# A change to a kernel

A Trainium2 kernel in Tile. Each change is traced through the code before it is run; then its result is given, and at the end why.

## The inputs

From the reference program:

~~~python
kernel_name = 'mk_gps_d2_gnn_r16_e8e491'
~~~

The reference program's inputs, by name, type and shape:

~~~text
x: float32 [625, 512]
src: int32 [10000]
dst: int32 [10000]
edge_type_2: int32 [10000]
L0_gnn_basis1: float32 [30, 512, 512]
L0_gnn_att1: float32 [2, 30]
L0_gnn_gate_w1: float32 [2, 512, 1]
L0_gnn_root1: float32 [512, 512]
L0_gnn_bias1: float32 [512]
L0_gnn_basis2: float32 [30, 512, 512]
L0_gnn_att2: float32 [2, 30]
L0_gnn_gate_w2: float32 [2, 512, 1]
L0_gnn_root2: float32 [512, 512]
L0_gnn_bias2: float32 [512]
L0_mix_kqv_w: float32 [512, 1536]
L0_mix_kqv_b: float32 [1536]
L0_mix_proj_w: float32 [512, 512]
L0_mix_proj_b: float32 [512]
L0_mix_n1_g: float32 [512]
L0_mix_n1_b: float32 [512]
L0_mix_n2_g: float32 [512]
L0_mix_n2_b: float32 [512]
L0_mix_mlp_w1: float32 [512, 512]
L0_mix_mlp_b1: float32 [512]
L0_mix_mlp_w2: float32 [512, 512]
L0_mix_mlp_b2: float32 [512]
L0_mix_w: float32 [256, 512]
L0_ffn_router_w: float32 [64, 512]
L0_ffn_w1: float32 [128, 512]
L0_ffn_b1: float32 [128]
L0_ffn_w2: float32 [512, 128]
L0_ffn_b2: float32 [512]
L1_gnn_norm1_g: float32 [512]
L1_gnn_norm1_b: float32 [512]
L1_gnn_norm2_g: float32 [512]
L1_gnn_norm2_b: float32 [512]
L1_gnn_W_conv: float32 [512, 512]
L1_gnn_b_conv: float32 [512]
L1_gnn_Wq: float32 [512, 512]
L1_gnn_Wk: float32 [512, 512]
L1_gnn_Wv: float32 [512, 512]
L1_gnn_Wo: float32 [512, 512]
L1_gnn_proj: float32 [256, 64]
L1_mix_w_qkv: float32 [1536, 512]
L1_mix_w_proj: float32 [512, 512]
L1_mix_b_proj: float32 [512]
L1_ffn_Wg: float32 [512, 8]
L1_ffn_bg: float32 [8]
L1_ffn_W1: float32 [8, 512, 2048]
L1_ffn_b1: float32 [8, 2048]
L1_ffn_W2: float32 [8, 2048, 512]
L1_ffn_b2: float32 [8, 512]
~~~

## The kernel

This version passes the check below. Parts that the changes do not touch are left out, as marked.

~~~python
from contextlib import ExitStack
import numpy as np
import concourse.bass as bass
import concourse.tile as tile
from concourse import mybir
from concourse.bass import ds
from concourse._compat import with_exitstack
F32 = mybir.dt.float32
F32R = mybir.dt.float32r
F16 = mybir.dt.float16
BF16 = mybir.dt.bfloat16
I32 = mybir.dt.int32
U32 = mybir.dt.uint32
AF = mybir.ActivationFunctionType
OP = mybir.AluOpType
AX = mybir.AxisListType
PSUM = bass.MemoryType.PSUM
N, D = 625, 512
TP, NT = 125, 5
FC, FW = 4, 628
HALF = 314
E = 10000
EP, ET = 125, 80
NB, NR = 30, 2
# ... lines 25 to 32 stand in the diff
    V, S, G, T, Q = nc.vector, nc.scalar, nc.gpsimd, nc.tensor, nc.sync
    def dump(name, ap):
        if dbg is not None:
            dbg(tc, name, ap)
    cp = ctx.enter_context(tc.tile_pool(name="cp", bufs=1))
    big = ctx.enter_context(tc.tile_pool(name="big", bufs=1))
    sm = ctx.enter_context(tc.tile_pool(name="sm", bufs=2))
# ... lines 40 to 59 stand in the diff
    tri = cp.tile([128, 128], BF16, name="tri")
# ... lines 61 to 68 stand in the diff
        Q.dma_start(t, I[name])
        return t
    def rowbias(name, tag="rb", src=None, bufs=1):
        a = I[name] if src is None else src
# ... lines 73 to 96 stand in the diff
        V.tensor_scalar_add(ve, var, eps)
        V.tensor_single_scalar(t.bitcast(I32), ve.bitcast(I32), 1, op=OP.arith_shift_right)
        V.tensor_scalar(y.bitcast(I32), t.bitcast(I32), -1.0, float(0x5F3759DF), op0=OP.mult, op1=OP.add)
        V.tensor_scalar_mul(vh, ve, -0.5)
        for _ in range(3):
            V.tensor_tensor(t, y, y, op=OP.mult)
            V.tensor_tensor(t, t, vh, op=OP.mult)
            V.scalar_tensor_tensor(y, t, 1.5, y, op0=OP.add, op1=OP.mult)
        return y
    def layernorm(src, eps, dst):
        mv = sm.tile([TP, NT, 2], F32, name="ln_mv", tag="ln_mv")
        for t in range(NT):
            st = sm.tile([TP, 6], F32, name="ln_st", tag="ln_st")
            V.bn_stats(st, src[:, t])
            V.bn_aggr(mv[:, t], st)
        rs = rsqrt(mv[:, :, 1], eps, TP, NT)
        for t in range(NT):
            V.tensor_scalar(dst[:, t], src[:, t], mv[:, t, 0:1], rs[:, t : t + 1],
                            op0=OP.subtract, op1=OP.mult)
    def pad(t):
        V.memset(f32(t)[:, :, N:FW], 0.0)
# ... lines 118 to 127 stand in the diff
            pad(hi)
            pad(lo)
        if full is not None:
            pad(full)
        for t in range(NT):
            ps = ps1("tp").rearrange("p (c n) -> p c n", c=FC)
# ... lines 134 to 142 left out
    def mm_fm(ps, pairs, m, first=True, last=True):
# ... lines 144 to 153 left out
    def mm_tm(ps, pairs, t, ncols=512):
        n = len(pairs)
        for i, ((xh, xl), (wh, wl)) in enumerate(pairs):
            for c in range(FC):
                sl = slice(TP * t, TP * t + TP)
                seq = [(xh, wh), (xh, wl), (xl, wh)]
                for j, (x, w) in enumerate(seq):
# ... lines 161 to 163 left out
        return ps[:, :, :HALF]
    def h2(ap):
        return ap.rearrange("p (h n) -> p h n", h=2)
# ... lines 167 to 179 stand in the diff
    kqvb = colbias("L0_mix_kqv_b_c", 8)
    mb1 = colbias("L0_mix_mlp_b1")
    fb1 = colbias("L0_ffn_b1", 1)
# ... lines 183 to 187 left out
    for ly in (1, 2):
        a = I[f"L0_gnn_att{ly}"]
        t = cp.tile([128, NR, NB], F32, name=f"att{ly}")
        Q.dma_start(t, bass.AP(tensor=a.tensor, offset=a.offset, ap=[[0, 128], [NB, NR], [1, NB]]))
        b = cp.tile([120, 144], F32, name=f"attbd{ly}")
        V.memset(b, 0.0)
        for r in range(NR):
            for ic in range(4):
                k = 16 + r * 64 + ic * 16
                Q.dma_start(b[ic * NB : ic * NB + NB, k : k + 1], a[r].rearrange("(b o) -> b o", o=1))
        att[ly] = (t, b)
    xn_t = ftile("xn")
# ... lines 200 to 206 stand in the diff
        def carve(p, shape, dt, at=None):
            n = -(-int(np.prod(shape)) * (4 if dt in (F32, I32) else 2) // 4)
            o = off[0] if at is None else at
            if at is None:
                off[0] += n
            t = base[:p, o : o + n]
            t = t if dt == F32 else t.bitcast(dt)
# ... lines 214 to 220 stand in the diff
        G.iota(io10, pattern=[[1, NKEY]], base=0, channel_multiplier=0,
               allow_small_or_imprecise_dtypes=True)
        ioS = carve(128, [NS], F32)
        G.iota(ioS, pattern=[[1, NS]], base=0, channel_multiplier=0,
               allow_small_or_imprecise_dtypes=True)
        io128 = carve(128, [128], F16)
        G.iota(io128, pattern=[[1, 128]], base=0, channel_multiplier=0,
               allow_small_or_imprecise_dtypes=True)
        it = carve(EP, [ET], F32)
        V.tensor_scalar(it, srcf, float(TP), None, op0=OP.is_ge)
# ... lines 231 to 238 left out
        V.scalar_tensor_tensor(key, tyf, float(NT), it, op0=OP.mult, op1=OP.add)
        oh = carve(EP, [ET, NKEY], BF16)
        V.tensor_tensor(oh, key.rearrange("p (t o) -> p t o", o=1).broadcast_to([EP, ET, NKEY]),
                        io10[:EP].rearrange("p (o k) -> p o k", o=1).broadcast_to([EP, ET, NKEY]),
                        op=OP.is_equal)
        pt = ps1("ab_tot")
        for k in range(NKEY):
# ... lines 246 to 251 stand in the diff
                        op=OP.mult)
        rk = ps2("ab_rank")
        hw = ET * NKEY // 2
        ohf = oh.rearrange("p t k -> p (t k)")
        pvf = pv.rearrange("p t k -> p (t k)")
        for h in range(2):
            T.matmul(rk[:EP, h, :hw], tri[:EP, :EP], ohf[:, hw * h : hw * h + hw], start=True, stop=False)
            T.matmul(rk[:EP, h, :hw], onesb[:ET, :EP], pvf[:, hw * h : hw * h + hw], start=False, stop=True)
        prod = carve(EP, [ET, NKEY], F32, at=0)
# ... lines 261 to 267 stand in the diff
        cm = carve(128, [1], F32)
# ... lines 269 to 282 stand in the diff
               allow_small_or_imprecise_dtypes=True)
        pk = carve(EP, [2 * ET], F16)
        pkv = pk.rearrange("p (t a) -> p t a", a=2)
# ... lines 286 to 297 left out
        for k in range(NKEY):
# ... lines 299 to 311 left out
            dst = AT[r][:TP, :, TP * i : TP * i + TP]
# ... lines 313 to 321 left out
    def dense_adjacency():
        iof = sm.tile([128, N], F32, name="iof", tag="T", bufs=3)
        G.iota(iof, pattern=[[1, N]], base=0, channel_multiplier=0, allow_small_or_imprecise_dtypes=True)
# ... lines 325 to 327 left out
        def count(part, row, col, r, dst):
# ... lines 329 to 331 left out
            with tc.For_i(0, ET) as t:
                ei = sm.tile([EP, 3], I32, name="dn_i", tag="rb", bufs=1)
# ... lines 334 to 349 left out
            Q.dma_start(dst, o)
        for part in range(NT):
            for r in range(NR):
                count(part, "dst", "src", r, ATf[r][part])
            count(part, "src", "dst", None, ASf[part])
    dump("AT0", f32(AT[0][:TP]))
    dump("AT1", f32(AT[1][:TP]))
    def mix0():
        lnx = ftile("lnx")
        layernorm(xn, eps3, tm(lnx))
        hT = (fm(ftile("hT_hi", F32R)), fm(ftile("hT_lo", F32R)))
        pad(hT[0])
        pad(hT[1])
        for c in range(FC):
            ps = ps2("tp2")
            for t in range(NT):
                b, q = divmod(t, 4)
                T.transpose(ps[:, b, TP * q : TP * q + TP], tm(lnx)[:, t, 128 * c : 128 * c + 128], ident[:TP, :TP])
            full = sm.tile([128, N], F32, name="hfull", tag="T", bufs=3)
            for b, (lo, hi) in enumerate(((0, 500), (500, 625))):
# ... lines 370 to 384 stand in the diff
            W = load_w(I["L0_mix_kqv_w"][:, 512 * off : 512 * off + 512], "kqv%d" % off)
            xh, xl = fm(ftile(which + "T_hi", F32R)), fm(ftile(which + "T_lo", F32R))
            pxd = ps1(which + "_xd")
            for m in range(FC):
                ps = ps2(which + "T")
                mm_fm(ps, [(W, hT)], m)
                b = kqvb[:, 4 * off + m : 4 * off + m + 1]
                S.activation(h2(xh[:, m]), v2(ps), AF.Identity, bias=b)
                V.scalar_tensor_tensor(h2(xl[:, m]), v2(ps), b, h2(f32(xh[:, m])), op0=OP.add, op1=OP.subtract)
                sq = sm.tile([128, FW], F32, name="sq", tag="T", bufs=3)
                S.activation(h2(sq), v2(ps), AF.Square, bias=b)
                for t in range(NT):
                    T.matmul(pxd[:TP, 2 * t : 2 * t + 2], sq[:, TP * t : TP * t + TP], half_c,
                             start=m == 0 and t == 0, stop=m == FC - 1, skip_group_check=True)
# ... lines 399 to 405 stand in the diff
        kph, kpl = kp_t[:, 0], kp_t[:, 1]
        for t, ps, nx in feature_side("k", 0):
# ... lines 408 to 414 stand in the diff
            e = sm.tile([TP, 256], F32, name="kpe", tag="U", bufs=2)
            S.activation(e, ps[:TP, :256], AF.Exp, bias=nx)
            pt = ps1("qpT").rearrange("p (m n) -> p m n", m=4)
            for m in range(2):
                T.transpose(pt[:, m, :TP], e[:, 128 * m : 128 * m + 128], ident[:TP, :TP])
            sl = slice(TP * t, TP * t + TP)
            S.copy(qph[:, :, sl], pt[:, :2, :TP])
            V.tensor_tensor(qpl[:, :, sl], pt[:, :2, :TP], f32(qph[:, :, sl]), op=OP.subtract)
        VW = 514
        vh = ftile("v_hi", F32R)[:TP, : NT * VW].rearrange("p (t d) -> p t d", t=NT)
        vl = ftile("v_lo", F32R)[:TP, : NT * VW].rearrange("p (t d) -> p t d", t=NT)
        V.memset(f32(vh[:, :, 0:2]), 1.0)
        V.memset(f32(vl[:, :, 0:2]), 0.0)
# ... lines 428 to 434 stand in the diff
            S.copy(vh[:, t, 2:], vf)
            G.tensor_tensor(vl[:, t, 2:], vf, f32(vh[:, t, 2:]), op=OP.subtract)
        kv_t = ftile("kv", F32R)[:, : 4 * VW].rearrange("p (a m n) -> p a m n", a=2, m=2)
# ... lines 438 to 452 left out
        for t in range(NT):
# ... lines 454 to 461 left out
            V.tensor_scalar(den, ps[:TP, 0, 0:1], 1.0 / 256, 1e-8, op0=OP.mult, op1=OP.add)
            V.reciprocal(den, den)
            V.tensor_scalar(y[:, t, :256], ps[:TP, 0, 2:258], 1.0 / 256, den, op0=OP.mult, op1=OP.mult)
            V.tensor_scalar(y[:, t, 256:], ps[:TP, 1, :256], 1.0 / 256, den, op0=OP.mult, op1=OP.mult)
        yT = to_fm(y, "yT")
        W = load_w(I["L0_mix_proj_w"], "proj")
# ... lines 468 to 474 stand in the diff
            G.tensor_tensor(y2[:, t], y2[:, t], f32(vl[:, t, 2:]), op=OP.add)
        lny = ftile("lny")
        layernorm(y2, eps3, tm(lny))
        yT = (fm(ftile("h2T_hi", F32R)), fm(ftile("h2T_lo", F32R)))
        pad(yT[0])
        pad(yT[1])
        for c in range(FC):
            ps = ps2("tp2")
            for t in range(NT):
                b, q = divmod(t, 4)
                T.transpose(ps[:, b, TP * q : TP * q + TP], tm(lny)[:, t, 128 * c : 128 * c + 128], ident[:TP, :TP])
            full = sm.tile([128, N], F32, name="hfull", tag="T", bufs=3)
            for b, (lo, hi) in enumerate(((0, 500), (500, 625))):
# ... lines 488 to 494 stand in the diff
            ps = ps2("mlp1")
            mm_fm(ps, [(W, yT)], m)
# ... lines 497 to 507 stand in the diff
            Q.dma_start(xr, I["x"][TP * t : TP * t + TP])
# ... lines 509 to 543 stand in the diff
        gs = sm.tile([2, FW], F32, name=name + "_s", tag="T", bufs=3)
        S.activation(h2(gs), ps[:2, :, :HALF], AF.Sigmoid)
        pt = ps1(name + "_t")
        for t in range(NT):
            T.transpose(pt[:TP, 2 * t : 2 * t + 2], gs[:, TP * t : TP * t + TP], ident[:2, :2])
        g = sm.tile([TP, NT, NR], F32, name=name, tag="gate")
# ... lines 550 to 552 left out
    for ly in (1, 2):
        raw = sm.tile([128, FC, NR], F32, name="gwraw", tag="gwraw")
# ... lines 555 to 559 left out
    def gate_stationary(ly):
        wt = wtile("gate", F32R)
# ... lines 562 to 579 left out
    def aggregate(ysrc, g, r, ly):
# ... lines 581 to 587 left out
        for m in range(FC):
            ps = ps2("z")
            ms = slice(128 * m, 128 * m + 128)
            for t in range(NT):
                for j, y in enumerate((yh, yl)):
                    for h in range(2):
                        T.matmul(ps[:, h, :HALF], y[:, t, ms], AT[r][:TP, t, HALF * h : HALF * h + HALF],
                                 start=t == 0 and j == 0, stop=t == NT - 1 and j == 1)
# ... lines 596 to 621 stand in the diff
        V.tensor_tensor(hT[1][:, m], h1T[:, m], f32(hT[0][:, m]), op=OP.subtract)
    h1 = tm(ftile("h1"))
    for t in range(NT):
        ps = ps1("h1t")
        for c in range(FC):
            T.transpose(ps[:TP, 128 * c : 128 * c + 128], h1T[:, c, TP * t : TP * t + TP], ident)
        S.copy(h1[:, t], ps[:TP])
    dump("h1", h1)
    g = gates(gate_stationary(2), hT, "gate2")
# ... lines 631 to 646 stand in the diff
    dump("x1", x1)
    def ffn0(x1):
# ... lines 649 to 661 stand in the diff
        ps = ps2("rt")
        mm_fm(ps, [((hv[0][:, 0], hv[1][:, 0]), xT)], 0)
        lg = sm.tile([64, FW], F32, name="lg", tag="T", bufs=3)
        S.copy(h2(lg), ps[:64, :, :HALF])
        ps = ps2("f0")
        mm_fm(ps, [((hv[0][:, 1], hv[1][:, 1]), xT)], 0)
        full = sm.tile([128, FW], F32, name="f0full", tag="T", bufs=3)
        S.activation(h2(full), v2(ps), AF.Gelu, bias=fb1)
# ... lines 670 to 677 left out
        pr, oh, mk, pm, io64, _ = r3
        ptv = pt[:TP, :320].rearrange("p (t e) -> p t e", t=NT)
        mx = sm.tile([TP, NT], F32, name="mx", tag="mx")
        V.tensor_reduce(mx, ptv, axis=AX.X, op=OP.max)
        V.tensor_tensor(pr, ptv, mx.rearrange("p (t o) -> p t o", o=1).broadcast_to([TP, NT, 64]), op=OP.subtract)
        S.activation(pr, pr, AF.Exp)
        V.tensor_reduce(mx, pr, axis=AX.X, op=OP.add)
# ... lines 685 to 693 left out
        G.iota(io64, pattern=[[0, NT], [1, 64]], base=0, channel_multiplier=0, allow_small_or_imprecise_dtypes=True)
        V.tensor_tensor(oh, io64, ixf[:, :, 0:1].broadcast_to([TP, NT, 64]), op=OP.is_equal)
        V.tensor_tensor(mk, io64, ixf[:, :, 1:2].broadcast_to([TP, NT, 64]), op=OP.is_equal)
        V.tensor_tensor(mk, mk, oh, op=OP.add)
        mb = sm.tile([TP, NT, 64], BF16, name="mb", tag="T", bufs=3)
        V.tensor_copy(mb, mk)
        V.tensor_tensor(pm, pr, mk, op=OP.mult)
# ... lines 701 to 709 left out
        V.tensor_reduce(gk, pm, axis=AX.X, op=OP.add)
        b2 = rowbias("L0_ffn_b2")
        x2 = tm(ftile("x2"))
        for t in range(NT):
            ps = ps1("f0o")
            sl = slice(TP * t, TP * t + TP)
            for j, (a, b) in enumerate(((0, hi), (0, lo), (1, hi))):
                T.matmul(ps[:TP], ft[:, a, sl], b[:, 1024:1536], start=j == 0, stop=j == 2)
            V.tensor_tensor(x2[:, t], ps[:TP], b2, op=OP.add)
            V.scalar_tensor_tensor(x2[:, t], x2[:, t], gk[:, t : t + 1], x1[:, t], op0=OP.mult, op1=OP.add)
# ... lines 720 to 727 stand in the diff
        mv = ex.tile([128, FC, 2], F32, name=name + "_mv", tag="bn_mv", bufs=2)
        for c in range(FC):
            st = ex.tile([128, 2, 6], F32, name="bn_st", tag="bn_st", bufs=2)
            V.bn_stats(st[:, 0], src[:, c, :512])
            V.bn_stats(st[:, 1], src[:, c, 512:N])
            V.bn_aggr(mv[:, c], st)
        y = rsqrt(mv[:, :, 1], eps5, 128, FC)
# ... lines 735 to 754 stand in the diff
        for t in range(NT):
# ... lines 756 to 762 stand in the diff
        xbT = fm(ftile("xbT"))
        for c in range(FC):
            V.tensor_scalar(xbT[:, c, :N], full[:, c, :N], mv[:, c, 0:1], sc[:, c : c + 1], op0=OP.subtract, op1=OP.mult)
            S.activation(xbT[:, c, :N], xbT[:, c, :N], AF.Identity, bias=b1n[:, c : c + 1])
        xbh, xbl = tm(ftile("xb_hi", F32R)), tm(ftile("xb_lo", F32R))
# ... lines 768 to 787 left out
        with tc.If(crowded()):
            onesf = sm.tile([128, 128], F32, name="onesf", tag="U", bufs=2)
            V.memset(onesf, 1.0)
            for m in range(-1, FC):
# ... lines 792 to 803 left out
                else:
                    fl = sm.tile([128, FW], F32, name="agf", tag="T", bufs=3)
                    V.tensor_tensor(h2(fl), v2(ps), h2(rdeg), op=OP.mult)
                    S.copy(ah[:, m], fl)
                    G.tensor_tensor(al[:, m], fl, f32(ah[:, m]), op=OP.subtract)
        pre = fm(ftile("pre"))
        for m in range(FC):
            ps = ps2("conv")
# ... lines 812 to 818 stand in the diff
        pj = sm.tile([128, 256], F32, name="projT", tag="U", bufs=2)
        for k in range(2):
            Q.dma_start(pj[64 * k : 64 * k + 64], I["L1_gnn_proj"])
        hb = ex.tile([128, 2], F32, name="hb", tag="hb", bufs=1)
# ... lines 823 to 832 stand in the diff
            for m in range(FC):
                for c in range(FC):
                    T.matmul(ps[:, m], W[:, c, 128 * m : 128 * m + 128], full[:, c, :128], start=c == 0, stop=c == FC - 1)
            tq, sq = sa[:, 2 * k], sa[:, 2 * k + 1]
            S.activation(tq, ps, AF.Copy, scale=sc4)
            S.activation(sq, tq, AF.Square)
            pd = ps1("diag")
            for c in range(FC):
# ... lines 841 to 847 stand in the diff
                puv = pu.rearrange("p b (h m) -> p (b h) m", m=256)
                for hh in range(4):
                    h = 4 * hg + hh
                    po = 64 * (h % 2)
                    T.matmul(puv[:, 2 * (hh % 2) + hh // 2], tq[po : po + 64, h // 2], pj[po : po + 64], start=True, stop=True)
                mx = ex.tile([128, 4], F32, name="umax", tag="umax", bufs=2)
# ... lines 854 to 872 left out
                ev = eu[:, 4 * hg : 4 * hg + 4]
                V.tensor_scalar(ev, ev, 1.0 / 16, 1e-6, op0=OP.mult, op1=OP.add)
        W = raw_w("L1_gnn_Wv")
        ps = ps1("av")
        for c in range(FC):
            T.matmul(ps, full[:, c, :128], W[:, c], start=c == 0, stop=c == FC - 1)
# ... lines 879 to 885 stand in the diff
                T.matmul(ps[:, h // 4, 65 * (h % 4) : 65 * (h % 4) + 65],
# ... lines 887 to 893 stand in the diff
                h, mc = divmod(4 * b + k, 2)
                T.transpose(pt[:, k], expu["Wq"][:, h, 128 * mc : 128 * mc + 128], ident)
            (V.tensor_copy if b % 2 else S.copy)(qT[:, 4 * b : 4 * b + 4], pt)
        ps = ps2("attn")
# ... lines 898 to 901 left out
        at = sm.tile([128, 8, 64], F32, name="attn", tag="T", bufs=3)
# ... lines 903 to 914 left out
        W = raw_w("L1_gnn_Wo")
        ps = ps1("wo").rearrange("p (c n) -> p c n", c=FC)
# ... lines 917 to 936 left out
        W = load_w(wqkv[:, 512:1024], "mk")
# ... lines 938 to 942 left out
        W = load_w(wqkv[:, 1024:], "mv")
# ... lines 944 to 948 left out
        W = load_w(wqkv[:, :512], "mq")
# ... lines 950 to 954 left out
        ps = ps1("mkv").rearrange("p (c n) -> p c n", c=FC)
# ... lines 956 to 959 left out
        bd = sm.tile([128, FC, 128], F32, name="bd", tag="U", bufs=2)
# ... lines 961 to 971 left out
        W = load_w(I["L1_mix_w_proj"], "mproj")
        bb = ex.tile([128, FC], F32, name="bb", tag="bb", bufs=2)
        V.tensor_tensor(bb, bproj, b2n, op=OP.add)
        for m in range(FC):
            ps = ps2("mproj")
            mm_fm(ps, [(W, (oh_, ol_))], m)
            for h in range(2):
                o = pre[:, m, HALF * h : min(HALF * h + HALF, N)]
                V.scalar_tensor_tensor(o, ps[:, h, : o.shape[-1]], bb[:, m : m + 1], o, op0=OP.add, op1=OP.add)
        x3 = tm(ftile("x3"))
        for t in range(NT):
            ps = ps1("x3t")
            for c in range(FC):
# ... lines 985 to 991 stand in the diff
    xT = to_fm(tm(lx), "x4T")
    raw = ex.tile([128, FC, 8], F32, name="wg", tag="wg", bufs=1)
    Q.dma_start(raw, I["Wg"])
    bgc = ex.tile([8, 1], F32, name="bg", tag="bg", bufs=1)
    Q.dma_start(bgc, I["bg"])
    wt = wtile("wgp", F32R)
# ... lines 998 to 1001 left out
    ps = ps2("rt1")
# ... lines 1003 to 1017 left out
    G.iota(io8, pattern=[[0, NT], [1, 8]], base=0, channel_multiplier=0, allow_small_or_imprecise_dtypes=True)
# ... lines 1019 to 1028 left out
    V.tensor_tensor(mb, oh1, oh2, op=OP.add)
    V.tensor_tensor(oh2, oh2, w12[:, 1].broadcast_to([TP, NT, 8]), op=OP.mult)
    V.tensor_tensor(cmb, cmb, oh2, op=OP.add)
# ... lines 1032 to 1038 left out
    ei = ex.tile([TP, 8], U32, name="ei", tag="eidx", bufs=1)
# ... lines 1040 to 1044 left out
    cs = ex.tile([TP, 8, NT], F32, name="cs", tag="cs", bufs=1)
    for p in range(8):
        V.tensor_scalar(oh1, io8, ef[:, p : p + 1], None, op0=OP.is_equal)
        V.tensor_tensor(oh1, oh1, cmb, op=OP.mult)
# ... lines 1049 to 1054 left out
    L.close()
    dump("cs", cs)
    dump("eidx", eidx)
    dump("na", na[:, 0:1])
    with tc.tile_pool(name="fy", bufs=1, space=PSUM) as fy:
# ... lines 1060 to 1066 stand in the diff
                hi, lo = wtile("fhi", F32R), wtile("flo", F32R)
                S.copy(hi, raw.rearrange("p k w o -> p (k w o)"))
                G.tensor_tensor(lo, raw.rearrange("p k w o -> p (k w o)"), f32(hi), op=OP.subtract)
                return [w.rearrange("p (k w o) -> p k w o", k=2, w=2) for w in (hi, lo)]
# ... lines 1071 to 1076 left out
                    ht = big.tile([128, 2576], F32R, tag="F", name="hT", bufs=NF)[:, : 2 * FW]
# ... lines 1078 to 1122 left out
def layout(inputs):
# ... lines 1124 to 1134 left out
              "L1_gnn_b_conv", "L1_mix_b_proj"):
        o[k] = col(a[k])
    o["L0_mix_kqv_b_c"] = col(a["L0_mix_kqv_b"][:1024])
# ... lines 1138 to 1150 stand in the diff
    o["bg"] = a["L1_ffn_bg"].reshape(8, 1).copy()
    o["W1"] = np.ascontiguousarray(a["L1_ffn_W1"].reshape(8, 4, 128, 16, 128).transpose(0, 3, 2, 1, 4))
    o["W2"] = a["L1_ffn_W2"].reshape(8, 16, 128, 512)
    o["b1"] = np.ascontiguousarray(a["L1_ffn_b1"].reshape(8, 16, 128).transpose(0, 2, 1))
    return o
def kernel(**inputs):
# ... lines 1157 to 1160 left out
    I = {k[3:]: nc.dram_tensor(k, v.shape, mybir.dt.from_np(v.dtype), kind="ExternalInput").ap()
# ... lines 1162 to 1167 left out
~~~

## The check

Each version is built for the chip and then run in the instruction-level simulator with its race detector on. The run must end, and the outputs must be finite and agree with the reference within bounds. A version can fail by a data race, a semaphore race, a deadlock, NaN or inf, wrong values, a read of memory that it has not written, or a refusal by the build. The simulator fills memory that was never written with NaN and refuses most reads of bytes that still belong to an earlier tile. Tile gives a tile its slot at its first write; tiles of one tag take their slots in the order in which the code first writes them, while other ready work may be reordered; a deadlock over slots is found when the kernel is built. The race detector takes semaphore waits and drains, with what follows from them, as order. Queue order serves between TensorE's matmuls and transposes, except in the row-tile case below; on another engine it does not order a compute instruction's write after an earlier compute instruction's read, whatever the distance. It also counts as data races, when nothing orders them, two engines on one PSUM bank and 32-partition quadrant, reads included; two matmuls from different row tiles of one tiling mode into one bank and quadrant; and two Pool instructions in which different Q7 cores both read or both write the same 16 partitions, the cores being counted from each operand's start partition. A wait on an engine's compute instruction covers its earlier compute instructions. Most reads of SBUF or PSUM bytes last written under another tensor's name are refused, padding included.

## Change 1, to the kernel above

~~~diff
--- before.py
+++ after.py
@@ -25,8 +25,7 @@
 CAPT = 9
 NKEY = 2 * NT
 NS = NKEY * CAPT
-OD1, OD2 = 320, 352
-BLK = 8
+SPLIT = {1: (512, 512, 0, 0), 2: (512, 512, 512, 0)}
 @with_exitstack
 def gps_kernel(ctx: ExitStack, tc: tile.TileContext, I: dict, out: bass.AP, dbg=None):
     nc = tc.nc
@@ -40,20 +39,22 @@
     dram = ctx.enter_context(tc.tile_pool(name="dram", bufs=1, space=bass.MemoryType.DRAM))
     top = ExitStack()
     bp_ = []
-    NF, NW, NBAS = 8, 6, 5
+    NF, NW, NBAS = 8, 4, 5
     def ftile(name, dt=F32):
         return big.tile([128, 2576], dt, tag="F", name=name, bufs=NF)
     def fm(t):
         return t[:, : FC * FW].rearrange("p (c n) -> p c n", c=FC)
     def tm(t):
         return t[:TP, : NT * D].rearrange("p (t d) -> p t d", t=NT)
-    def wtile(name, dt=F32):
-        return big.tile([128, 2048], dt, tag="W", name=name, bufs=NW)
+    def wtile(name, dt=F32, tag="W"):
+        return big.tile([128, 2048], dt, tag=tag, name=name, bufs=NW)
+    def btile(name, n):
+        return bp_[0].tile([128, 1024], F32, tag="B", name=name, bufs=NBAS)[:, :n]
     def w4(t):
         return t.rearrange("p (c o) -> p c o", c=FC)
     def f32(ap):
         return ap.bitcast(F32)
-    jp = cp.tile([128, 128], I32, name="jp")
+    jp = sm.tile([128, 128], I32, name="jp", tag="U", bufs=2)
     G.iota(jp, pattern=[[1, 128]], base=0, channel_multiplier=-1)
     ident = cp.tile([128, 128], F32, name="ident")
     V.tensor_scalar(ident, jp, 0.0, None, op0=OP.is_equal)
@@ -61,8 +62,6 @@
     V.tensor_scalar(tri, jp, 0.0, None, op0=OP.is_gt)
     onesb = cp.tile([128, 128], BF16, name="onesb")
     V.memset(onesb, 1.0)
-    ones_r = cp.tile([128, 128], F32R, name="ones_r")
-    V.memset(f32(ones_r), 1.0)
     eps5, eps3 = 1e-5, 1e-3
     def colbias(name, n=FC):
         t = cp.tile([128, n], F32, name="c_" + name)
@@ -73,24 +72,17 @@
         t = sm.tile([128, D], F32, name="r_" + name, tag=tag, bufs=bufs)
         Q.dma_start(t[:TP], bass.AP(tensor=a.tensor, offset=a.offset, ap=[[0, TP], [1, D]]))
         return t[:TP]
-    def split_w(raw, name, lo_eng=None):
-        hi = wtile(name + "_hi", F32R)
-        lo = wtile(name + "_lo", F32R)
-        S.copy(hi, raw)
-        (lo_eng or G).tensor_tensor(lo, raw, f32(hi), op=OP.subtract)
-        return w4(hi), w4(lo)
-    def load_w(src, name, scale=None, lo_eng=None):
-        raw = wtile(name + "_raw")
-        Q.dma_start(w4(raw), src.rearrange("(c p) o -> p c o", p=128))
-        if scale is None:
-            return split_w(raw, name, lo_eng)
-        hi = wtile(name + "_hi", F32R)
-        lo = wtile(name + "_lo", F32R)
-        for c in range(FC):
-            S.activation(w4(hi)[:, c], w4(raw)[:, c], AF.Copy, scale=scale[:, c : c + 1])
-            V.scalar_tensor_tensor(w4(lo)[:, c], w4(raw)[:, c], scale[:, c : c + 1],
-                                   f32(w4(hi)[:, c]), op0=OP.mult, op1=OP.subtract)
-        return w4(hi), w4(lo)
+    def load_w(src, name, tag="W", cols=512, w=None):
+        if w is None:
+            w = w4(wtile(name + "_hi", F32R, tag)), w4(wtile(name + "_lo", F32R, tag))
+        hi, lo = w
+        for c2 in range(2):
+            raw = btile(name + "_raw", 2 * cols).rearrange("p (c o) -> p c o", c=2)
+            Q.dma_start(raw, src[256 * c2 : 256 * c2 + 256].rearrange("(c p) o -> p c o", p=128))
+            cs = slice(2 * c2, 2 * c2 + 2)
+            S.copy(hi[:, cs], raw)
+            G.tensor_tensor(lo[:, cs], raw, f32(hi[:, cs]), op=OP.subtract)
+        return hi, lo
     def rsqrt(var, eps, p, n):
         r = sm.tile([p, 4, n], F32, name="rsq", tag="rsq")
         ve, vh, y, t = (r[:, k] for k in range(4))
@@ -118,10 +110,13 @@
     L = ExitStack()
     bp_.append(top.enter_context(tc.tile_pool(name="bas", bufs=1)))
     pp = L.enter_context(tc.tile_pool(name="pp", bufs=1, space=PSUM))
+    NPB = 2
     def ps2(name):
         return pp.tile([128, 2, 512], F32, tag="mm", name=name, bufs=2)
     def ps1(name):
-        return pp.tile([128, 512], F32, tag="b", name=name, bufs=3)
+        return pp.tile([128, 512], F32, tag="b", name=name, bufs=NPB)
+    def psr(name):
+        return ps2(name)[:, 0]
     def to_fm(src, name, full=None, split=True):
         if split:
             hi, lo = fm(ftile(name + "_hi", F32R)), fm(ftile(name + "_lo", F32R))
@@ -167,13 +162,6 @@
     x_sb = ftile("x_sb")
     for t in range(NT):
         G.dma_start(tm(x_sb)[:, t], I["x"][TP * t : TP * t + TP])
-    edges = {}
-    for nm in ("src", "dst", "edge_type_2"):
-        ti = sm.tile([EP, ET], I32, name="ei_" + nm, tag="ei", bufs=1)
-        Q.dma_start(ti, I[nm].rearrange("(p t) -> p t", p=EP))
-        tf = cp.tile([EP, ET], F32, name="ef_" + nm)
-        V.tensor_copy(tf, ti)
-        edges[nm] = tf
     bias1 = colbias("L0_gnn_bias1")
     n1g, n1b = colbias("L0_mix_n1_g"), colbias("L0_mix_n1_b")
     n2g, n2b = colbias("L0_mix_n2_g"), colbias("L0_mix_n2_b")
@@ -200,7 +188,7 @@
     xn = tm(xn_t)
     layernorm(tm(x_sb), eps5, xn)
     dump("xn", xn)
-    AT = [cp.tile([128, NT, FW], F32R, name=f"AT{r}") for r in range(NR)]
+    AT = [p.tile([128, NT, FW], F32R, name=f"AT{r}") for r, p in enumerate((bp_[0], cp))]
     def build_adjacency():
         base = ftile("adj")
         off = [ET * NKEY]
@@ -214,7 +202,11 @@
             if len(shape) == 2:
                 t = t.rearrange("p (a b) -> p a b", b=shape[1])
             return t
-        srcf, dstf, tyf = edges["src"], edges["dst"], edges["edge_type_2"]
+        srcf, dstf, tyf = (carve(EP, [ET], F32) for _ in range(3))
+        for k, (tf, nm) in enumerate(((srcf, "src"), (dstf, "dst"), (tyf, "edge_type_2"))):
+            ti = carve(EP, [ET], I32, at=k * ET)
+            Q.dma_start(ti, I[nm].rearrange("(p t) -> p t", p=EP))
+            V.tensor_copy(tf, ti)
         for r in range(NR):
             V.memset(f32(AT[r])[:, :, N:FW], 0.0)
         io10 = carve(128, [NKEY], F32)
@@ -246,6 +238,7 @@
             T.matmul(pt[:ET, k : k + 1], oh[:, :, k], onesb[:EP, 0:1], start=True, stop=True)
         totb = carve(ET, [NKEY], BF16)
         V.tensor_copy(totb, pt[:ET, :NKEY])
+        pv_at = off[0]
         pv = carve(ET, [ET, NKEY], BF16)
         V.tensor_tensor(pv, tri[:ET, :ET].rearrange("p (t o) -> p t o", o=1).broadcast_to([ET, ET, NKEY]),
                         totb.rearrange("p (o k) -> p o k", o=1).broadcast_to([ET, ET, NKEY]),
@@ -261,7 +254,7 @@
         pf = prod.rearrange("p t k -> p (t k)")
         V.tensor_tensor(pf.rearrange("p (h n) -> p h n", h=2), rk[:EP, :, :hw],
                         ohf.rearrange("p (h n) -> p h n", h=2), op=OP.mult)
-        pos = carve(EP, [ET], F32)
+        pos = carve(EP, [ET], F32, at=pv_at + 0 * ET)
         V.tensor_reduce(pos, prod, axis=AX.X, op=OP.add)
         pc = ps1("ab_cnt")
         T.matmul(pc[:, :NKEY], onesb[:ET, :], totb, start=True, stop=True)
@@ -269,14 +262,14 @@
         V.tensor_reduce(cm, pc[:, :NKEY], axis=AX.X, op=OP.max)
         flag = cp.tile([128, 1], I32, name="flag")
         V.tensor_copy(flag, cm)
-        posi = carve(EP, [ET], I32)
+        posi = carve(EP, [ET], I32, at=pv_at + 1 * ET)
         V.tensor_copy(posi, pos)
         V.tensor_single_scalar(posi, posi, 7, op=OP.arith_shift_right)
-        hi = carve(EP, [ET], F32)
+        hi = carve(EP, [ET], F32, at=pv_at + 2 * ET)
         V.tensor_copy(hi, posi)
-        slo = carve(EP, [ET], F32)
+        slo = carve(EP, [ET], F32, at=pv_at + 3 * ET)
         V.scalar_tensor_tensor(slo, hi, -128.0, pos, op0=OP.mult, op1=OP.add)
-        shi = carve(EP, [ET], F32)
+        shi = carve(EP, [ET], F32, at=pv_at + 4 * ET)
         V.scalar_tensor_tensor(shi, key, float(CAPT), hi, op0=OP.mult, op1=OP.add)
         ioN = carve(128, [N + 1], F16, at=2 * NS)[:, :N]
         G.iota(ioN, pattern=[[1, N]], base=1, channel_multiplier=0,
@@ -370,15 +363,10 @@
                 S.activation(full[:, lo:hi], ps[:, b, : hi - lo], AF.Identity,
                              bias=n1b[:, c : c + 1], scale=n1g[:, c : c + 1])
             S.copy(hT[0][:, c, :N], full)
-            V.tensor_tensor(hT[1][:, c, :N], full, f32(hT[0][:, c, :N]), op=OP.subtract)
+            G.tensor_tensor(hT[1][:, c, :N], full, f32(hT[0][:, c, :N]), op=OP.subtract)
         wT = {}
-        wraw = wtile("mixw_raw")
-        ww = w4(wraw)[:, :, :256]
-        Q.dma_start(ww, I["L0_mix_w"].rearrange("(c p) o -> p c o", p=128))
         wt = wtile("mixw", F32R).rearrange("p (a c o) -> p a c o", a=2, c=FC)
-        S.copy(wt[:, 0], ww)
-        G.tensor_tensor(wt[:, 1], ww, f32(wt[:, 0]), op=OP.subtract)
-        wT = (wt[:, 0], wt[:, 1])
+        wT = load_w(I["L0_mix_w"], "mixw", cols=256, w=(wt[:, 0], wt[:, 1]))
         half_c = cp.tile([128, 2], F32, name="half_c")
         V.memset(half_c, -0.5)
         def feature_side(which, off):
@@ -399,7 +387,7 @@
             nxd = sm.tile([TP, 2 * NT], F32, name="nxd", tag="nxd")
             V.tensor_copy(nxd, pxd[:TP, : 2 * NT])
             for t in range(NT):
-                ps = ps1(which + "_w")
+                ps = psr(which + "_w")
                 mm_tm(ps[:TP, :256], [((xh, xl), wT)], t, 256)
                 yield t, ps, nxd[:, 2 * t : 2 * t + 1]
         kp_t = ftile("kp", F32R)[:TP, :2560].rearrange("p (a t m) -> p a t m", a=2, m=256)
@@ -408,7 +396,7 @@
             e = sm.tile([TP, 256], F32, name="kpe", tag="U", bufs=2)
             S.activation(e, ps[:TP, :256], AF.Exp, bias=nx)
             S.copy(kph[:, t], e)
-            V.tensor_tensor(kpl[:, t], e, f32(kph[:, t]), op=OP.subtract)
+            G.tensor_tensor(kpl[:, t], e, f32(kph[:, t]), op=OP.subtract)
         qp_t = ftile("qp", F32R)[:, : 4 * FW].rearrange("p (a m n) -> p a m n", a=2, m=2)
         qph, qpl = qp_t[:, 0], qp_t[:, 1]
         for t, ps, nx in feature_side("q", 1):
@@ -428,7 +416,7 @@
         W = load_w(I["L0_mix_kqv_w"][:, 1024:1536], "kqv2")
         vb = rowbias("L0_mix_kqv_b_v")
         for t in range(NT):
-            ps = ps1("v")
+            ps = psr("v")
             mm_tm(ps[:TP], [(hT, W)], t)
             vf = sm.tile([TP, D], F32, name="vf", tag="U", bufs=2)
             V.tensor_tensor(vf, ps[:TP], vb, op=OP.add)
@@ -468,7 +456,7 @@
         pb = rowbias("L0_mix_proj_b")
         y2 = tm(ftile("y2"))
         for t in range(NT):
-            ps = ps1("proj")
+            ps = psr("proj")
             mm_tm(ps[:TP], [(yT, W)], t)
             V.tensor_tensor(y2[:, t], ps[:TP], pb, op=OP.add)
             G.tensor_tensor(y2[:, t], y2[:, t], f32(vh[:, t, 2:]), op=OP.add)
@@ -488,7 +476,7 @@
                 S.activation(full[:, lo:hi], ps[:, b, : hi - lo], AF.Identity,
                              bias=n2b[:, c : c + 1], scale=n2g[:, c : c + 1])
             S.copy(yT[0][:, c, :N], full)
-            V.tensor_tensor(yT[1][:, c, :N], full, f32(yT[0][:, c, :N]), op=OP.subtract)
+            G.tensor_tensor(yT[1][:, c, :N], full, f32(yT[0][:, c, :N]), op=OP.subtract)
         W = load_w(I["L0_mix_mlp_w1"], "mlp1")
         gT = (fm(ftile("gT_hi", F32R)), fm(ftile("gT_lo", F32R)))
         for m in range(FC):
@@ -497,11 +485,11 @@
             full = sm.tile([128, FW], F32, name="gfull", tag="T", bufs=3)
             S.activation(h2(full), v2(ps), AF.Gelu, bias=mb1[:, m : m + 1])
             S.copy(gT[0][:, m], full)
-            V.tensor_tensor(gT[1][:, m], full, f32(gT[0][:, m]), op=OP.subtract)
+            G.tensor_tensor(gT[1][:, m], full, f32(gT[0][:, m]), op=OP.subtract)
         W = load_w(I["L0_mix_mlp_w2"], "mlp2")
         b2 = rowbias("L0_mix_mlp_b2")
         for t in range(NT):
-            ps = ps1("mlp2")
+            ps = psr("mlp2")
             mm_tm(ps[:TP], [(gT, W)], t)
             G.tensor_tensor(y2[:, t], y2[:, t], b2, op=OP.add)
             xr = sm.tile([TP, D], F32, name="xr", tag="U", bufs=2)
@@ -509,35 +497,55 @@
             G.tensor_tensor(y2[:, t], y2[:, t], xr, op=OP.add)
             V.tensor_tensor(y2[:, t], y2[:, t], ps[:TP], op=OP.add)
         return y2
-    xmix = mix0()
-    dump("xmix", xmix)
-    def relation_weights(ly, od):
-        n = D - od
+    def relation_weights(ly):
         at, abd = att[ly]
-        raws = [w4(bp_[0].tile([128, 2048], F32, tag="R", name=f"w{ly}_{r}", bufs=2)) for r in range(NR)]
-        bd, bp = I[f"basisd{ly}"], I[f"basisp{ly}"]
-        for b in range(NB):
-            for hf in range(2):
-                bt = bp_[0].tile([128, 2, od], F32, tag="B", name="bas", bufs=NBAS)
-                Q.dma_start(bt, bd[b, hf])
+        hi = [w4(wtile(f"w{ly}_{r}_hi", F32R, "WR")) for r in range(NR)]
+        lo = [w4(wtile(f"w{ly}_{r}_lo", F32R, "WR")) for r in range(NR)]
+        def on_vector(c, od):
+            acc = [pp.tile([128, 512], F32, tag="acc", name="acc", bufs=2) for r in range(NR)]
+            for b in range(0, NB, 2):
+                bt = btile("bas", 2 * od).rearrange("p (k o) -> p k o", k=2)
+                Q.dma_start(bt, I[f"bd{ly}_{c}"][b // 2])
+                for k in range(2):
+                    for r in range(NR):
+                        o, sc = acc[r][:, :od], at[:, r, b + k : b + k + 1]
+                        if b + k == 0:
+                            V.tensor_scalar(o, bt[:, k], sc, None, op0=OP.mult)
+                        else:
+                            V.scalar_tensor_tensor(o, bt[:, k], sc, o, op0=OP.mult, op1=OP.add)
+                yield
+            for r in range(NR):
+                S.copy(hi[r][:, c, :od], acc[r][:, :od])
+                V.tensor_tensor(lo[r][:, c, :od], acc[r][:, :od], f32(hi[r][:, c, :od]), op=OP.subtract)
+        def on_tensor(c, od):
+            n = D - od
+            gq = 2 if n > 256 else 4
+            for blk in range(2):
+                ps = ps1("comb")
+                for q in range(16 // gq):
+                    bt = btile("basp", gq * n)[:120].rearrange("p (g o) -> p g o", g=gq)
+                    Q.dma_start(bt, I[f"bp{ly}_{c}"][blk, q])
+                    for g in range(gq):
+                        k = q * gq + g
+                        T.matmul(ps[:, :n], abd[:, 16 - k : 144 - k], bt[:, g], start=k == 0, stop=k == 15)
+                    yield
+                p0 = 64 * blk
                 for r in range(NR):
-                    o = raws[r][:, 2 * hf : 2 * hf + 2, :od]
-                    if b == 0:
-                        V.tensor_scalar(o, bt, at[:, r, b : b + 1], None, op0=OP.mult)
-                    else:
-                        V.scalar_tensor_tensor(o, bt, at[:, r, b : b + 1], o, op0=OP.mult, op1=OP.add)
-        for blk in range(BLK if n else 0):
-            ps = pp.tile([128, 512], F32, tag="cb", name="comb", bufs=1)
-            for hf in range(4):
-                bt = bp_[0].tile([120, 4, n], F32, tag="B", name="basp", bufs=NBAS)
-                Q.dma_start(bt, bp[blk, hf])
-                for g in range(4):
-                    gg = hf * 4 + g
-                    T.matmul(ps[:, :n], abd[:, 16 - gg : 144 - gg], bt[:, g], start=gg == 0, stop=gg == 15)
-            for r in range(NR):
-                p0 = 64 * (blk % 2)
-                S.copy(raws[r][p0 : p0 + 64, blk // 2, od:], ps[64 * r : 64 * r + 64, :n])
-        return raws
+                    full = sm.tile([128, FW], F32, name="cfull", tag="T", bufs=3)[p0 : p0 + 64, :n]
+                    S.copy(full, ps[64 * r : 64 * r + 64, :n])
+                    S.copy(hi[r][p0 : p0 + 64, c, od:], full)
+                    G.tensor_tensor(lo[r][p0 : p0 + 64, c, od:], full, f32(hi[r][p0 : p0 + 64, c, od:]), op=OP.subtract)
+        def chain(f, todo):
+            for c, od in todo:
+                yield from f(c, od)
+        a = chain(on_vector, [(c, od) for c, od in enumerate(SPLIT[ly]) if od])
+        b = chain(on_tensor, [(c, od) for c, od in enumerate(SPLIT[ly]) if od < D])
+        live = [a, b]
+        while live:
+            for g in list(live):
+                if next(g, 0) == 0:
+                    live.remove(g)
+        return [(hi[r], lo[r]) for r in range(NR)]
     def gates(gw, XT, name):
         ps = ps2(name)
         mm_fm(ps, [(gw, XT)], 0)
@@ -596,26 +604,26 @@
             S.copy(h2(zh[:, m]), v2(ps))
             V.tensor_tensor(h2(zl[:, m]), v2(ps), h2(f32(zh[:, m])), op=OP.subtract)
         return zh, zl
-    xm_d = dram.tile([TP, NT, D], F32, name="xm_d")
-    Q.dma_start(xm_d, xmix)
-    raws = relation_weights(1, OD1)
     xT = to_fm(xn, "xnT")
     g = gates(gate_stationary(1), xT, "gate1")
     xn_d = dram.tile([TP, NT, D], F32, name="xn_d")
     Q.dma_start(xn_d, xn)
     Z = [aggregate(xn, g, r, 1) for r in range(NR)]
+    Wroot = load_w(I["L0_gnn_root1"], "root1")
+    Wr = relation_weights(1)
     with tc.If(crowded()):
         dense_adjacency()
         for r in range(NR):
             aggregate_dense(xn_d, g, r, Z[r])
-    Wroot = load_w(I["L0_gnn_root1"], "root1")
-    Wr = [split_w(raws[r].rearrange("p c o -> p (c o)"), f"w1_{r}") for r in range(NR)]
     h1T = fm(ftile("h1T"))
     for m in range(FC):
         ps = ps2("h1")
         mm_fm(ps, [(Wroot, xT), (Wr[0], Z[0]), (Wr[1], Z[1])], m)
         S.activation(h2(h1T[:, m]), v2(ps), AF.Relu, bias=bias1[:, m : m + 1])
-    raws = relation_weights(2, OD2)
+    xmix = mix0()
+    dump("xmix", xmix)
+    xm_d = dram.tile([TP, NT, D], F32, name="xm_d")
+    Q.dma_start(xm_d, xmix)
     hT = (fm(ftile("h1T_hi", F32R)), fm(ftile("h1T_lo", F32R)))
     for m in range(FC):
         S.copy(hT[0][:, m], h1T[:, m])
@@ -631,16 +639,25 @@
     h1_d = dram.tile([TP, NT, D], F32, name="h1_d")
     Q.dma_start(h1_d, h1)
     Z = [aggregate(h1, g, r, 2) for r in range(NR)]
+    Wroot = load_w(I["L0_gnn_root2"], "root2")
+    Wr = relation_weights(2)
     with tc.If(crowded()):
         for r in range(NR):
             aggregate_dense(h1_d, g, r, Z[r])
-    Wroot = load_w(I["L0_gnn_root2"], "root2")
-    Wr = [split_w(raws[r].rearrange("p c o -> p (c o)"), f"w2_{r}") for r in range(NR)]
+    G.tensor_tensor(AT[0][:TP, :, :N], f32(AT[0][:TP, :, :N]), f32(AT[1][:TP, :, :N]), op=OP.add)
+    AS = AT[1]
+    for i in range(NT):
+        ps = ps2("as")
+        for jt in range(NT):
+            b, q = divmod(jt, 4)
+            T.transpose(ps[:TP, b, TP * q : TP * q + TP], f32(AT[0][:TP, jt, TP * i : TP * i + TP]), ident[:TP, :TP])
+        S.copy(AS[:TP, i, :500], ps[:TP, 0, :500])
+        S.copy(AS[:TP, i, 500:N], ps[:TP, 1, :TP])
     x1 = tm(ftile("x1"))
     Q.dma_start(x1, xm_d)
     bias2 = rowbias("L0_gnn_bias2")
     for t in range(NT):
-        ps = ps1("x1")
+        ps = psr("x1")
         mm_tm(ps[:TP], [(hT, Wroot), (Z[0], Wr[0]), (Z[1], Wr[1])], t)
         G.tensor_tensor(x1[:, t], x1[:, t], bias2, op=OP.add)
         V.tensor_tensor(x1[:, t], x1[:, t], ps[:TP], op=OP.add)
@@ -649,13 +666,13 @@
         lx = ftile("ln2")
         layernorm(x1, eps5, tm(lx))
         xT = to_fm(tm(lx), "x1T")
-        raw = wtile("f0raw")
+        raw = wtile("f0raw", tag="WR")
         rw = raw[:, :1024].rearrange("p (a c o) -> p a c o", a=2, c=FC)
         for k in range(2):
             Q.dma_start(rw[:, 0, :, 64 * k : 64 * k + 64], I["L0_ffn_router_w"].rearrange("(c p) o -> p c o", p=128))
         Q.dma_start(rw[:, 1], I["L0_ffn_w1"].rearrange("(c p) o -> p c o", p=128))
         Q.dma_start(raw[:, 1024:1536], I["L0_ffn_w2"])
-        hi, lo = wtile("f0hi", F32R), wtile("f0lo", F32R)
+        hi, lo = wtile("f0hi", F32R, "WR"), wtile("f0lo", F32R, "WR")
         S.copy(hi[:, :1536], raw[:, :1536])
         G.tensor_tensor(lo[:, :1536], raw[:, :1536], f32(hi[:, :1536]), op=OP.subtract)
         hv = [w[:, :1024].rearrange("p (a c o) -> p a c o", a=2, c=FC) for w in (hi, lo)]
@@ -720,8 +737,14 @@
         return x2
     x2 = ffn0(x1)
     dump("x2", x2)
+    L.close()
     top.close()
     ex = ctx.enter_context(tc.tile_pool(name="ex", bufs=1))
+    L = ctx.enter_context(ExitStack())
+    pp = L.enter_context(tc.tile_pool(name="pp1", bufs=1, space=PSUM))
+    NPB = 4
+    def btile(name, n):
+        return ex.tile([128, 1024], F32, tag="B", name=name, bufs=2)[:, :n]
     def xtile(name, dt=F32):
         return ex.tile([128, 2576], dt, tag="X", name=name, bufs=1)
     def bn_cols(src, g, name):
@@ -735,20 +758,11 @@
         sc = ex.tile([128, FC], F32, name=name + "_sc", tag="bn_sc", bufs=2)
         V.tensor_tensor(sc, y, g, op=OP.mult)
         return mv, sc
-    def layer1(x2):
+    def layer1(x2, AS):
         lx = ftile("ln3")
         layernorm(x2, eps5, tm(lx))
         full = fm(xtile("xn3T"))
         xT = to_fm(tm(lx), "x3T", full=full)
-        G.tensor_tensor(AT[0][:TP, :, :N], f32(AT[0][:TP, :, :N]), f32(AT[1][:TP, :, :N]), op=OP.add)
-        AS = AT[1]
-        for i in range(NT):
-            ps = ps2("as")
-            for jt in range(NT):
-                b, q = divmod(jt, 4)
-                T.transpose(ps[:TP, b, TP * q : TP * q + TP], f32(AT[0][:TP, jt, TP * i : TP * i + TP]), ident[:TP, :TP])
-            S.copy(AS[:TP, i, :500], ps[:TP, 0, :500])
-            S.copy(AS[:TP, i, 500:N], ps[:TP, 1, :TP])
         ones_r = sm.tile([128, 128], F32R, name="ones_r", tag="U", bufs=2)
         V.memset(f32(ones_r), 1.0)
         ps = ps2("deg")
@@ -756,7 +770,7 @@
             for h in range(2):
                 T.matmul(ps[:, h, :HALF], ones_r[:TP], AS[:TP, t, HALF * h : HALF * h + HALF],
                          start=t == 0, stop=t == NT - 1)
-        rdeg = wtile("rdeg")[:, :FW]
+        rdeg = ex.tile([128, FW], F32, name="rdeg", tag="rdeg", bufs=1)
         V.tensor_scalar_max(h2(rdeg), v2(ps), 1.0)
         V.reciprocal(rdeg, rdeg)
         mv, sc = bn_cols(full, g1, "bn1")
@@ -812,7 +826,7 @@
             mm_fm(ps, [(Wc, (ah, al))], m)
             S.activation(h2(pre[:, m]), v2(ps), AF.Relu, bias=bconv[:, m : m + 1])
         def raw_w(name):
-            w = wtile(name)
+            w = wtile(name, tag="WR")
             Q.dma_start(w4(w), I[name].rearrange("(c p) o -> p c o", p=128))
             return w4(w)
         sc4 = 64.0 ** -0.25
@@ -823,10 +837,8 @@
         V.memset(hb, 0.0)
         V.memset(hb[0:64, 0:1], 0.5)
         V.memset(hb[64:128, 1:2], 0.5)
-        sa = wtile("att_small").rearrange("p (k c n) -> p k c n", k=4, c=FC)
+        sa = wtile("att_small", tag="WR").rearrange("p (k c n) -> p k c n", k=4, c=FC)
         expu = {}
-        def ytile(name):
-            return ex.tile([128, 2048], F32, tag="Y", name=name, bufs=2)
         for k, nm in enumerate(("Wq", "Wk")):
             W = raw_w("L1_gnn_" + nm)
             ps = ps1(nm).rearrange("p (c n) -> p c n", c=FC)
@@ -841,7 +853,7 @@
                 T.matmul(pd[:, 2 * c : 2 * c + 2], sq[:, c], hb, start=True, stop=True)
             dg = ex.tile([128, 8], F32, name="dg", tag="dg", bufs=2)
             V.tensor_copy(dg, pd[:, :8])
-            eu = ytile("expu" + nm).rearrange("p (h m) -> p h m", h=8)
+            eu = wtile("expu" + nm, tag="WR").rearrange("p (h m) -> p h m", h=8)
             expu[nm] = eu
             for hg in range(2):
                 pu = ps2("u")
@@ -879,7 +891,7 @@
         av = sm.tile([128, 8, 65], F32, name="av", tag="T", bufs=3)
         V.memset(av[:, :, 64:65], 1.0)
         S.copy(av[:, :, :64], ps.rearrange("p (h d) -> p h d", h=8))
-        kv = wtile("att_kv")[:, : 2 * 8 * 65].rearrange("p (m h d) -> p m h d", m=2, h=8)
+        kv = wtile("att_kv", tag="WR")[:, : 2 * 8 * 65].rearrange("p (m h d) -> p m h d", m=2, h=8)
         for mc in range(2):
             ps = ps2("akv")
             for h in range(8):
@@ -887,7 +899,7 @@
                          expu["Wk"][:, h, 128 * mc : 128 * mc + 128], av[:, h], start=True, stop=True)
             for b in range(2):
                 S.copy(kv[:, mc, 4 * b : 4 * b + 4], ps[:, b, :260].rearrange("p (h d) -> p h d", h=4))
-        qT = wtile("att_qT").rearrange("p (k n) -> p k n", n=128)
+        qT = wtile("att_qT", tag="WR").rearrange("p (k n) -> p k n", n=128)
         for b in range(4):
             pt = ps1("qfT").rearrange("p (k n) -> p k n", n=128)
             for k in range(4):
@@ -985,7 +997,7 @@
                 T.transpose(ps[:TP, 128 * c : 128 * c + 128], pre[:, c, TP * t : TP * t + TP], ident)
             V.tensor_tensor(x3[:, t], x2[:, t], ps[:TP], op=OP.add)
         return x3
-    x3 = layer1(x2)
+    x3 = layer1(x2, AS)
     dump("x3", x3)
     lx = ftile("ln4")
     layernorm(x3, eps5, tm(lx))
@@ -1060,7 +1072,7 @@
         def expert(e, wts, b1, b2):
             ys = [fy.tile([128, 512], F32, tag="y", name=f"y{t}", bufs=5) for t in range(NT)]
             def hidden(f2):
-                raw = wtile("fraw").rearrange("p (k w o) -> p k w o", k=2, w=2)
+                raw = wtile("fraw", tag="WR").rearrange("p (k w o) -> p k w o", k=2, w=2)
                 for k in range(2):
                     Q.dma_start(raw[:, k, 0], I["W1"][ds(e, 1), 2 * f2 + k].rearrange("e p c j -> (e p) (c j)"))
                     Q.dma_start(raw[:, k, 1], I["W2"][ds(e, 1), 2 * f2 + k].rearrange("e p o -> (e p) o"))
@@ -1138,13 +1150,19 @@
     o["L0_mix_kqv_b_v"] = a["L0_mix_kqv_b"][1024:].copy()
     for k in ("L0_mix_w", "L0_ffn_router_w", "L0_ffn_w1", "L0_ffn_w2", "L1_gnn_proj", "L1_mix_w_qkv", "L1_mix_w_proj"):
         o[k] = np.ascontiguousarray(a[k].T)
-    for ly, od in ((1, OD1), (2, OD2)):
+    for ly in (1, 2):
         b = a[f"L0_gnn_basis{ly}"]
-        o[f"basisd{ly}"] = np.ascontiguousarray(
-            b[:, :, :od].reshape(NB, 2, 2, 128, od).transpose(0, 1, 3, 2, 4))
-        n = D - od
-        o[f"basisp{ly}"] = np.ascontiguousarray(
-            b[:, :, od:].reshape(NB, BLK, 4, 4, 4, n).transpose(1, 3, 2, 0, 4, 5).reshape(BLK, 4, 120, 4, n))
+        for c, od in enumerate(SPLIT[ly]):
+            bc = b[:, 128 * c : 128 * c + 128]
+            if od:
+                o[f"bd{ly}_{c}"] = np.ascontiguousarray(
+                    bc[:, :, :od].reshape(NB // 2, 2, 128, od).transpose(0, 2, 1, 3))
+            n = D - od
+            if n:
+                gq = 2 if n > 256 else 4
+                o[f"bp{ly}_{c}"] = np.ascontiguousarray(
+                    bc[:, :, od:].reshape(NB, 2, 4, 16 // gq, gq, n).transpose(1, 3, 2, 0, 4, 5)
+                    .reshape(2, 16 // gq, 120, gq, n))
         g = a[f"L0_gnn_gate_w{ly}"].reshape(2, 4, 128)
         o[f"gate{ly}"] = np.ascontiguousarray(g.transpose(2, 1, 0))
     o["Wg"] = np.ascontiguousarray(a["L1_ffn_Wg"].reshape(4, 128, 8).transpose(1, 0, 2))
~~~

### Trace

**Step 1. The hunks, in order.**
- Constants: `OD1, OD2, BLK` go; `SPLIT` divides each layer's four 128-row chunks between Vector and Tensor.
- Tiles: `NW` 6 to 4, `wtile` gains a tag, `btile` uses tag "B", `jp` moves to `sm` tag "U", `ones_r` leaves `cp`.
- `split_w` goes; `load_w` streams raw halves through "B".
- PSUM: "b" 3 to 2 slots, "cb" removed, "acc" with 2 added, `psr` borrows "mm".
- `edges` moves into the `adj` carve; `AT[0]` moves to the `bas` pool; five carves overlay `pv`.
- `mix0`: several subtractions move to Pool; `psr` replaces `ps1`.
- `relation_weights`: two generators fill hi/lo tiles under tag "WR".
- Order: `mix0()` moves from before the first GNN layer to after `h1T`; the root loads move earlier.
- The `AS` merge moves ahead of `x1`; `L.close()` is added and `pp`, `btile` and `NPB` are rebound.
- `rdeg` moves to `ex`; the layer 1 scratch moves to "WR"; the host layout follows `SPLIT`.

**Step 2. PSUM budget.** Do the banks fit? First `pp`: "mm" is 2 × 2 banks, "b" is 2, "acc" is 2, in all 8. `pp1`: 4 + 4 = 8. `L.close()` releases `pp` before `pp1` opens, and the later `L.close()` releases `pp1` before `fy`. The eight-bank total fits in both phases.

**Step 3. Carve overlays.** `ti` takes words 0..239 and the three float arrays 800..1039; `prod` later takes 0..799. `pv` is 800 BF16 = 400 words, and `pos, posi, hi, slo, shi` are 5 × 80 = 400 words. Does `pos` overwrite `pv` while matmuls read it? `prod` reads `rk`, which needs those matmuls, and `V.tensor_reduce(pos, prod, ...)` follows. All of it is one tile, so dependencies are tracked. The overlay holds.

**Step 4. `relation_weights`.** Layer 1, c=0: od=512, 15 loads of [128,2,512]; b=0,k=0 initialises `acc`, the last trip is b=28,k=1. The Vector operation has one PSUM tensor input (`o`) beside the SBUF `bt`, so the one-PSUM-input limit is met. c=2: n=512, gq=2, q=0..7, k=0..15; slice `16-k:144-k` runs from 16:144 to 1:129, inside 144 columns. Output row j = 64r+16ic+k, while the host's row is 64blk+16ic+gq·q+g. They agree. Layer 2, c=3 has the same n=512 path. `next(g, 0) == 0` is false for a yielded None and true at exhaustion. Pool reads `full` in SBUF, not PSUM. Four "WR" tiles fill four slots exactly, and "W" holds two root tiles. These numbers raise no fault.

**Step 5. AS merge.** `AT[0]` dies with `top.close()`. Its last readers are the transposes, now placed before that; `AS` is `AT[1]` in `cp`, whose columns N:FW stay zero from the memset. Layer 2's `aggregate` precedes the merge. Lifetimes agree with the code.

**Step 6. SBUF.** `cp` loses about 14.5 KB (AT[0] 12560, edges 960, two 512s), "ei" loses 320, `big` gains 2 × 8192, and `bas` goes from 31744 to 20480 + 12560 = 33040. The net is near +2.8 KB. The whole total needs lines left out, so it is not formed.

**Step 7. Tag "F", eight slots, with `mix0` moved.** Which tiles are live in the first layer's second `aggregate`? In code order: `xn`; `xT = to_fm(xn, "xnT")`, two tiles; then for each r the sources `yh, yl` and the results `zh, zl`. The allocation lines 581-587 are left out. The printed uses `y[:, t, ms]`, over five t and 512 columns, with `AT` in F32R, imply 2560 four-byte words for each y. `zh[:, m]` for four m of 628 implies 2512 for each z. Only "F" tiles (2576 words) are that large; "W" has 2048.

Trip r=0: xn 1 + xT 2 + y 2 + z 2 = 7. Trip r=1: y0 is released after its matmuls, Z[0] stays for `mm_fm(ps, [(Wroot, xT), (Wr[0], Z[0]), ...])`, and xT stays for the same line. Then xn 1 + xT 2 + Z0 2 + y1 2 + z1 2 = 9.

**Step 8. How did the earlier order fit nine into eight?** There `mix0()` had already read `xn`. The last readers were `to_fm`, the `xn_d` DMA and the scaling into y1, so `xn` could be released before the second z1 tile was written: eight. Layer 2 has the same pattern with `h1` in place of `xn`, and `h1`'s last readers are likewise its DMA and y1.

**Step 9. The changed order.** `mix0` still has `layernorm(xn, eps3, tm(lnx))`, and it now follows `Z`, `Wr` and `h1T`. So `xn` remains held through the second `aggregate`. With xn, xT 2, Z0 2, y1 2 and zh1 in all eight slots, `V.tensor_tensor(h2(zl[:, m]), ...)` at m=0 needs a ninth.

Can something free one? y1 is released only after the matmuls of m=3. "mm" has two slots: m=0 and m=1 can run, but m=2 needs m=0's `ps`, whose reader is the blocked zl write. `xn` needs the layernorm into `lnx`, itself an "F" tile first written after zl1 and `h1T`. xT and Z0 need the h1 matmuls, which need zl1. Every release waits on the blocked write.

**Step 10. Does `mix0` itself fit in its new place?** `h1T` replaces `xn` for most of it. Early: xn, h1T, lnx, hT 2 = 5; in the q trip: h1T, hT 2, kp, qT 2, qp = 7. The shortage is confined to the first layer's aggregate.

**Step 11. Weighing.** The slot cycle does not depend on timing, since first writes within a tag keep code order, and the build finds it before simulation. The remaining doubt is the unseen allocation in `aggregate` and the unformed SBUF total. The forecast is a slot deadlock on tag "F" at the second `zl`, caused by `xn` outliving the aggregate.

Verdict before the run: it deadlocks (chance of passing: 22 in 100).

### Result

The version deadlocked.

~~~text
DeadlockException: Deadlock detected!
Tile z1_lo_1514 (needed by I-1537, InstTensorTensor from kernel.py::605) is waiting for a slot of tag 'F' of pool 'big' (bufs=8); all of that tag's slots are held by xnT_hi_1315, xnT_lo_1316, xn_138, yg_hi_1501, yg_lo_1502, z0_hi_1407, z0_lo_1408, z1_hi_1513.
Tile z_1561 (needed by I-1562, InstMatmult from kernel.py::602) is waiting for a slot of tag 'mm' of pool 'pp' (bufs=2); all of that tag's slots are held by z_1515, z_1538.
Tile kqv0_lo_3174 (needed by I-3178, InstTensorTensor from kernel.py::84) is waiting for a slot of tag 'W' of pool 'big' (bufs=4); all of that tag's slots are held by kqv0_hi_3173, mixw_3161, root1_hi_1607, root1_lo_1608.
Tile kqv2_raw_3671 (needed by I-3672, InstDMACopy from kernel.py::81) is waiting for a slot of tag 'B' of pool 'bas' (bufs=5); all of that tag's slots are held by kqv0_raw_3175, kqv0_raw_3179, kqv1_raw_3412, kqv1_raw_3416, kqv2_raw_3667.
If the tiles on a line above must be live at the same time, raise bufs= for their tag or give some of them another tag.
  line 1182, in kernel: with tile.TileContext(nc) as tc:
~~~

## Trying a fix

Steps 7 to 9 found this: z1_lo_1514 is the ninth "F" tile of `bufs=8`, with xn_138 held for `mix0`; the "mm" line and likely the "W" and "B" lines follow. The repair must end `xn` at y1: `mix0` can read a copy reloaded from `xn_d`.

~~~diff
--- before.py
+++ after.py
@@ -621,4 +621,6 @@
         mm_fm(ps, [(Wroot, xT), (Wr[0], Z[0]), (Wr[1], Z[1])], m)
         S.activation(h2(h1T[:, m]), v2(ps), AF.Relu, bias=bias1[:, m : m + 1])
+    xn = tm(ftile("xn_r"))
+    Q.dma_start(xn, xn_d)
     xmix = mix0()
     dump("xmix", xmix)
~~~

`xn` now ends with its store and y1, so eight "F" tiles suffice. The reload comes after `h1T`: xT 2, Z 4, `h1T` and the copy make eight, and `lnx` waits only for the h1 matmuls. These also free root1 in "W". Risks are the unformed SBUF total, left-out lines, and Pool subtractions starting at partition 64 beside full-width ones on other cores, possibly a race that the deadlock hid. A pass is somewhat more likely than not. Chance of passing: 62 in 100.

The patched version passed the check.

The pass confirms that ending `xn` early clears the slot cycle, and shows no hidden race in the simulator; the patched version was not run on a chip. The patch cures the fault and keeps the whole change, at the cost of one reload of `xn_d` into an "F" slot. Moving only the layernorm of `mix0` ahead of the aggregates would not do, since `lnx`, also an "F" tile, would then be held in place of `xn`. "The repair must end `xn` at y1" is too strong: the message also offers a higher `bufs=`, untried here. That y1 is the last reader rests on left-out lines.

## Why change 1 failed

The rule comes from the stated check: a tile takes its slot at its first write, the tiles of one tag are first written in code order, and the build finds a deadlock over slots. A tile gives its slot back only after its last use. Before the change, `xmix = mix0()` stood ahead of the aggregates, so in code order the layernorm read `xn` before them and did not hold its slot through them.

On a chip. The build stops while the instructions are being ordered, so no program exists and nothing reaches a chip.

The trace in hindsight. The trace's forecast of a deadlock was right. Step 9 decided it: its list of eight holders and its stall at m=2 agree with the message.

The recounts hold: 7 tiles in trip r=0, 9 in trip r=1, 8 without `xn`; 8 PSUM banks; SBUF growth of 16384 + 1296 − 14544 − 320 = 2816 bytes. One sentence of step 7 is too wide: "Only "F" tiles (2576 words) are that large" passes over the `AT` tiles of 5 × 628 = 3140 words and the later `X` tiles of 2576, which does not change the count.

Step 7 inferred the `F` tiles of `aggregate` from shapes, since their allocation is left out; the message confirms them by name. Step 6 left the SBUF total open; the patched version passing the build settles that it fits. Step 10's finding that `mix0` fits in its new place also agrees with that pass, where `xn_r` takes the early slot that step 10 counted for `xn`.

To carry over. When a call moves later past code that fills a shared tag, list every tile the moved call still reads, and count that tag's slots at the peak in between with those tiles held.
